# A change to a kernel

A Trainium2 kernel in raw Bass. Each change is traced through the code before it is run; then its result is given, and at the end why.

## The inputs

The reference program's inputs, by name, type and shape:

~~~text
x: float32 [32, 128, 128]
ctx_1024: float32 [32, 128, 128]
mask_BxS2_if1: int32 [32, 128]
mask_BxS2_ik1: int32 [32, 128]
L0_xattn_W0: float32 [128, 128]
L0_xattn_W1: float32 [128, 128]
L0_ffn_router_w: float32 [8, 128]
L0_ffn_w1: float32 [8, 512, 128]
L0_ffn_b1: float32 [8, 512]
L0_ffn_w2: float32 [8, 128, 512]
L0_ffn_b2: float32 [8, 128]
L1_xattn_Wq: float32 [128, 128]
L1_xattn_bq: float32 [128]
L1_xattn_Wk: float32 [128, 128]
L1_xattn_bk: float32 [128]
L1_xattn_Wv: float32 [128, 128]
L1_xattn_bv: float32 [128]
L1_xattn_Wp: float32 [128, 128]
L1_xattn_bp: float32 [128]
L1_ffn_router_w: float32 [8, 128]
L1_ffn_router_b: float32 [8]
L1_ffn_W: float32 [8, 128, 256]
L1_ffn_V: float32 [8, 128, 256]
L1_ffn_W_out: float32 [8, 256, 128]
L2_xattn_ln1_w: float32 [128]
L2_xattn_ln1_b: float32 [128]
L2_xattn_ln2_w: float32 [128]
L2_xattn_ln2_b: float32 [128]
L2_xattn_Wq: float32 [128, 1024]
L2_xattn_Wkv: float32 [128, 2048]
L2_xattn_Wo: float32 [1024, 128]
L2_ffn_gate_w: float32 [128, 8]
L2_ffn_gate_up_w: float32 [8, 128, 512]
L2_ffn_down_w: float32 [8, 256, 128]
L3_xattn_Wq_w: float32 [128, 128]
L3_xattn_Wq_b: float32 [128]
L3_xattn_Wk_w: float32 [128, 128]
L3_xattn_Wk_b: float32 [128]
L3_ffn_gate_w: float32 [128, 8]
L3_ffn_w1: float32 [8, 128, 512]
L3_ffn_b1: float32 [8, 512]
L3_ffn_w2: float32 [8, 512, 128]
L3_ffn_b2: float32 [8, 128]
~~~

## The kernel

This version passes the check below. Parts that the changes do not touch are left out, as marked.

~~~python
from contextlib import ExitStack
import concourse.bass as bass
from concourse import mybir
import numpy as np
ALU = mybir.AluOpType
ACT = mybir.ActivationFunctionType
AX = mybir.AxisListType
F32 = mybir.dt.float32
BF16 = mybir.dt.bfloat16
I32 = mybir.dt.int32
U32 = mybir.dt.uint32
F32R = mybir.dt.float32r
P = 128
B = 32
G = 4
NG = B // G
E = 8
H1 = 512
# ... lines 19 to 21 left out
FAR = 1.0e6
CAPACITY = 256
RSQRT_SEED = 1597463007.0
# ... lines 25 to 32 stand in the diff
    BIAS_AT[_n] = (_at, _w)
    _at += _w
BIAS_WIDTH = _at
ROUTER_B_AT = BIAS_WIDTH
BIAS_TOTAL = BIAS_WIDTH + P
# ... lines 38 to 40 left out
        self.counter, self.seen = counter, 0
# ... lines 42 to 49 left out
        self.counter.value = self.base + turns * len(self.names)
class Chain:
    def __init__(self, eng):
        self.eng = eng
    def link(self, ins=None):
        self.eng.drain()
class Counter:
    def __init__(self, sem):
        self.sem, self.value = sem, 0
# ... lines 59 to 69 left out
def build(nc, A, out):
    with ExitStack() as top:
        names = set()
        def sb_in(ctx, name, shape, dt=F32):
            while name in names:
                name += "_"
            names.add(name)
            return ctx.enter_context(nc.sbuf_tensor(name, shape, dt))
        def sb(name, shape, dt=F32):
            return sb_in(top, name, shape, dt)
        def counter(name):
            return Counter(top.enter_context(nc.semaphore(name)))
        ps = top.enter_context(nc.psum_tensor("psum_banks", [P, 8, 512], F32))
        bank = [ps[:, i, :] for i in range(8)]
        X = sb("x_rows", [P, B, P])
        XN = sb("normed_rows", [P, B, P])
# ... lines 86 to 95 stand in the diff
        iota8 = sb("iota8", [P, E])
# ... lines 97 to 103 stand in the diff
        LG = sb("logits", [P, B, E])
        POS = sb("slots", [P, 2, B], U32)
        SOURCE = sb("source_rows", [P, TILES_TOP2], U32)
        WT = sb("mix_weights", [P, 2, B])
        tile_expert = sb("tile_expert", [1, TILES_TOP2], I32)
        iota_tile = sb("iota_tile", [P, TILES_TOP2])
        iota_slot = sb("iota_slot", [P, P])
# ... lines 111 to 113 left out
        ys = nc.dram_tensor("expert_rows", [TILES_TOP2 * P, P], F32).ap()
        bias_dram = nc.dram_tensor("bias_split", [3, BIAS_TOTAL], BF16).ap()
# ... lines 116 to 130 left out
        pe_done = counter("pe_done")
        act_done = counter("act_done")
# ... lines 133 to 135 left out
        rows_loaded = counter("rows_loaded")
# ... lines 137 to 141 left out
        rows_here = counter("rows_here")
        sorted_in = [counter(f"sorted_in{i}") for i in range(4)]
# ... lines 144 to 155 stand in the diff
        weights_a = counter("weights_a")
        weights_b = counter("weights_b")
# ... lines 158 to 162 left out
        def group(t, g):
            return t[:, bass.ds(g * G, G), :]
# ... lines 165 to 170 stand in the diff
        def group_rows(name, i, w):
            at = (i * W + w) * G
            return A[name][at:at + G].rearrange("t p d -> p t d")
        with ExitStack() as ph:
# ... lines 175 to 182 left out
            def _(pool):
                for c in stream_counters:
                    pool.drain().then_inc(c[3].sem, 1)
                pool.memset(ident[:, :], 0.0).then_inc(pool_done.sem, 1)
# ... lines 187 to 205 left out
            def _(dve):
                for c in stream_counters:
                    dve.drain().then_inc(c[2].sem, 1)
# ... lines 209 to 211 left out
            def _(pe):
                for c in stream_counters:
                    pe.drain().then_inc(c[0].sem, 1)
            @block.scalar
            def _(act):
                for c in stream_counters:
                    act.drain().then_inc(c[1].sem, 1)
                for w in range(W):
                    act.dma_start(group(CT, w), group_rows("ctx_1024", 0, w)).then_inc(ctx_loaded[w].sem, 16)
                act.dma_start(wsmall[:, 0, :], A["L0_xattn_W0"]).then_inc(first_weights.sem, 16)
                act.dma_start(wsmall[:, 1, :], A["L0_xattn_W1"]).then_inc(first_weights.sem, 16)
        dve_done.value, pool_done.value = 1, 4
# ... lines 224 to 226 left out
        def load_the_rest(sp, bsp, mbf, mraw):
            def load(dst, src, by_element=False, c=loaded):
                sp.dma_start(dst, src, allow_slow_non_contiguous=by_element).then_inc(c.sem, 16)
                c.value += 16
# ... lines 231 to 235 left out
            for name, width in BIAS_PARTS:
                at = BIAS_AT[name][0] // P
                src = A[name] if len(A[name].shape) == 1 else A[name].rearrange("e f -> (e f)")
                load(braw[:, at:at + width // P], src.rearrange("(p c) -> p c", p=P), c=split_raw)
# ... lines 240 to 246 stand in the diff
                load(wraw[:, i, :], A[name])
            load(router[:, 1, :], A["L1_ffn_router_w"].rearrange("e h -> h e"), True)
            load(router[:, 2, :], A["L2_ffn_gate_w"])
            load(router[:, 3, :], A["L3_ffn_gate_w"])
            for i, name in enumerate(("L3_xattn_Wq_b", "L3_xattn_Wk_b", "L2_xattn_ln1_w", "L2_xattn_ln1_b",
                                      "L2_xattn_ln2_w", "L2_xattn_ln2_b")):
                load(cols[:, i:i + 1], A[name].rearrange("(p a) -> p a", a=1))
            sp.wait_ge(bias_split_made.sem, 3)
            for k in range(3):
                for name, width in BIAS_PARTS + [("router_b", P)]:
                    at = BIAS_AT.get(name, (ROUTER_B_AT,))[0]
                    sp.dma_start(bias_dram[k, at:at + width].rearrange("(p c) -> p c", p=P),
                                 bsp[:, k, at // P:(at + width) // P]).then_inc(bias_stored.sem, 16)
            sp.wait_ge(masks_split_made.sem, 1)
# ... lines 261 to 272 stand in the diff
            bits = work[:, 2, :].bitcast(I32)
            ch.link(dve.tensor_scalar(sq, var, EPS, None, ALU.add))
            dve.tensor_scalar(half, sq, -0.5, None, ALU.mult)
            ch.link(dve.tensor_scalar(bits, sq.bitcast(I32), 1, None, ALU.logical_shift_right))
            ch.link(dve.tensor_scalar(rstd.bitcast(I32), bits, -1.0, RSQRT_SEED, ALU.mult, ALU.add))
            for _ in range(3):
                ch.link(dve.tensor_tensor(sq, rstd, rstd, ALU.mult))
                ch.link(dve.tensor_tensor(sq, sq, half, ALU.mult))
                ch.link(dve.scalar_tensor_tensor(rstd, sq, 1.5, rstd, ALU.add, ALU.mult))
        def norm_all(dve, ch, st, src, dst, signal, free=None, here=None):
# ... lines 283 to 309 left out
        def combine(dve, ch, g, slots):
            for k in range(slots):
                for j in range(G):
                    t = g * G + j
                    xt = flat(X[:, bass.ds(t, 1), :])
# ... lines 315 to 360 left out
        def tail_act(act, g, i, S, tl, turn_bank):
            act.wait_ge(S.pe.sem, S.PE.at(i, "turn_tail"))
            act.copy(flat(tl["turned"][:, :, :]), turn_bank[:, :]).then_inc(S.act.sem, S.ACT.tick("tail_turned"))
# ... lines 364 to 380 left out
        def attention_0():
            with ExitStack() as ph:
# ... lines 383 to 476 left out
                def _(act):
                    def body(w, i, S, t):
                        g, A_, B_ = i * W + w, t["A"], t["B"]
                        act.wait_ge(S.pe.sem, S.PE.at(i, "turn_ctx"))
                        act.copy(flat(group(CTT, g)), A_[:, :]).then_inc(S.act.sem, S.ACT.tick("ctx_turned"))
# ... lines 482 to 484 left out
                        act.copy(t["keys"][:, 1, :], A_[:, :]).then_inc(S.act.sem, S.ACT.tick("keys_kept"))
                        yield
                        for h in range(2):
                            act.wait_ge(S.pe.sem, S.PE.at(i, f"turn_u{h}"))
                            act.copy(flat(t["uT"][:, :, :]), B_[:, :]).then_inc(S.act.sem, S.ACT.tick(f"u_turned{h}"))
# ... lines 490 to 496 left out
                            act.copy(flat(t["probsT"]), B_[:, :]).then_inc(S.act.sem, S.ACT.tick(f"p_turned{h}"))
# ... lines 498 to 502 left out
                def _(dve):
                    ch = Chain(dve)
                    def body(w, i, S, t):
                        g, A_ = i * W + w, t["A"]
                        for h in range(2):
# ... lines 508 to 516 left out
                            for j in range(G):
                                dst, add = (t["u"][:, j, :], t["u"][:, j, :]) if h == 0 else (x_tile(g)(j), t["xu"][:, j, :])
# ... lines 519 to 529 left out
                        tail_norms(dve, ch, i, SS, st, T)
                        weave(tail_dve(dve, ch, i * W + w, i, SS[w], T[w]["tl"], T[w]["A"]) for w in range(W))
# ... lines 532 to 537 stand in the diff
                oh = sb_in(ph, "one_hot", [P, 2, B, E])
                ohb = sb_in(ph, "one_hot_bf", [P, B, E], BF16)
# ... lines 540 to 572 left out
                def _(pool):
                    def eight(i, s, first):
                        pool.wait_ge(tiles_marked.sem, i + (marked0 + 1))
                        pool.tensor_tensor(hot_tile[:, s, :, :], hot_tile[:, s, :, :].bitcast(F32),
                                           pair_row[:, :, :].rearrange("p b k -> p (b k)")[:, bass.ds(i * EIGHT, EIGHT)].unsqueeze(2).to_broadcast([P, EIGHT, n_tiles]),
                                           ALU.mult).then_inc(pairs_made.sem, 1)
                    eights(pool, eight)
                dv, pv, av = dve_done.value, pe_done.value, act_done.value
                @block.vector
                def _(dve):
# ... lines 583 to 595 left out
                    if top == 2:
                        dve.tensor_tensor(ohb[:, :, :], oh[:, 0, :, :], oh[:, 1, :, :], ALU.add).then_inc(dve_done.sem, 1)
                        dve.tensor_tensor(expo[:, :, 0], MX[:, :, 1], MX[:, :, 0], ALU.subtract).then_inc(dve_done.sem, 1)
                    else:
                        dve.tensor_copy(ohb[:, :, :], oh[:, 0, :, :]).then_inc(dve_done.sem, 1)
                        dve.tensor_tensor(expo[:, :, :], LG[:, :, :], MX[:, :, 0:1].to_broadcast([P, B, E]), ALU.subtract).then_inc(dve_done.sem, 1)
                    dve.wait_ge(pe_done.sem, pv + 1)
# ... lines 603 to 637 left out
                    ch.link(dve.scalar_tensor_tensor(slot_row[:, :], slot_tile[:, :], -float(P), slots, ALU.mult, ALU.add))
                    eights(dve, eight)
                    if not capacity:
                        ch.link(dve.tensor_tensor(tcmp[:, 0:n_tiles, :], iota_tile[0:1, 0:n_tiles].unsqueeze(2).to_broadcast([1, n_tiles, E]),
# ... lines 642 to 648 stand in the diff
                    if top == 2:
                        ch.link(dve.tensor_scalar(tmp[:, :, 0], expo[:, :, 1], 1.0, None, ALU.add))
                        ch.link(dve.reciprocal(WT[:, 0, :], tmp[:, :, 0]))
                        ch.link(dve.tensor_tensor(WT[:, 1, :], WT[:, 0, :], expo[:, :, 1], ALU.mult))
                        if capacity:
                            dve.tensor_tensor(WT[:, :, :], WT[:, :, :], keep[:, :, :], ALU.mult)
                    else:
                        ch.link(dve.tensor_reduce(tmp[:, :, 0], expo[:, :, :], AX.X, ALU.add))
                        dve.reciprocal(WT[:, 0, :], tmp[:, :, 0])
                @block.scalar
                def _(act):
                    act.wait_ge(dve_done.sem, dv + 2)
                    if top == 2:
                        act.activation(expo[:, :, 1], expo[:, :, 0], ACT.Exp).then_inc(act_done.sem, 1)
# ... lines 663 to 673 stand in the diff
                    pe.matmul(bank[0][:, 0:B * E], tri[:, :], ohb[:, :, :].rearrange("p b e -> p (b e)"), start=True, stop=True)
# ... lines 675 to 689 stand in the diff
                            ins = pe.matmul(bank[7][:, 0:n_tiles], hot_row[:, s, r, :], hot_tile[:, s, r, :], start=first and s == 0 and r == 0, stop=True, skip_group_check=True)
                        ins.then_inc(pairs_summed.sem, 1)
# ... lines 692 to 699 stand in the diff
        def experts(layer):
# ... lines 701 to 721 stand in the diff
                        for u in range(UNROLL):
                            step(q * UNROLL + (2 + u), (2 + u) % UNROLL)
                    for k in range(n_tiles - 2, n_tiles + 1):
                        step(k, k % UNROLL)
                def exists(j):
# ... lines 727 to 739 stand in the diff
                        if j >= 4:
                            pool.wait_ge(rows_turned.sem, j + (rows_turned.value - 3))
# ... lines 742 to 752 stand in the diff
                                pe.wait_ge(sorted_in[u].sem, sorted_in[u].value + 16 * (j // 4 + 1))
# ... lines 754 to 862 stand in the diff
        def gather_group(pool, g, top):
            for t in range(g * G, (g + 1) * G):
                for k in range(top):
                    dst = (XN, Y1)[k]
                    pool.indirect_dma_start(dst[:, t, :], None, ys, bass.IndirectOffsetOnAxis(ap=POS[:, k, t:t + 1], axis=0)).then_inc(gathered[g % 2].sem, 16)
# ... lines 868 to 872 left out
                c.value += 16 * G * top * NG // 2
            rows_here.value += NG
# ... lines 875 to 881 stand in the diff
                        (W2[:, 0:E * 256].rearrange("p (c d) -> p c d", d=P), A["L1_ffn_W_out"].rearrange("e (c p) d -> p (e c) d", p=P))]
            elif layer == 2:
# ... lines 884 to 890 stand in the diff
            done.value += 16 * len(srcs)
        def combine_and_store(top):
            with nc.Block() as block:
# ... lines 894 to 904 left out
                def _(sp):
                    with sp.Fori(0, NG) as g:
                        sp.wait_ge(combined.sem, g + 1)
                        sp.dma_start(out[bass.ds(g * G, G), :, :].rearrange("t p d -> p t d"), group(X, g)).then_inc(stored.sem, 16)
# ... lines 909 to 918 left out
        def attention_1(top_before):
            with ExitStack() as ph:
# ... lines 921 to 946 left out
                def _(dve):
# ... lines 948 to 952 left out
                    def soft_heads(i, S, t, src, name, at):
                        dst, red = t[name], t["red"]
                        dve.wait_ge(S.pe.sem, S.PE.at(i, name))
                        ch.link(dve.tensor_reduce(red[:, at, :], heads(src), AX.X, ALU.max))
                        dve.tensor_tensor(heads(dst), heads(src), wide(red[:, at, :]), ALU.subtract).then_inc(S.dve.sem, S.DVE.tick(f"{name}_less"))
# ... lines 958 to 961 left out
                        dve.tensor_tensor(heads(dst), heads(dst), wide(red[:, at + 1, :]), ALU.mult).then_inc(S.dve.sem, S.DVE.tick(f"{name}_soft"))
                        yield
                    def body(w, i, S, t):
# ... lines 965 to 968 left out
                        dve.tensor_tensor(t["kvm"][:, :, P:VX], B_[:, 0:G].unsqueeze(2).to_broadcast([P, G, 16]),
                                          blocks[:, P:VX].unsqueeze(1).to_broadcast([P, G, 16]), ALU.mult).then_inc(S.dve.sem, S.DVE.tick("kv_masked"))
# ... lines 971 to 975 left out
                        dve.tensor_tensor(o, o, t["q"], ALU.add).then_inc(S.dve.sem, S.DVE.tick("o"))
# ... lines 977 to 992 left out
                def _(act):
                    def body(w, i, S, t):
                        g, A_, B_ = i * W + w, t["A"], t["B"]
                        def keep(step, name, dst):
                            act.wait_ge(S.pe.sem, S.PE.at(i, step))
                            act.copy(flat(t[dst][:, :, :]), B_[:, :]).then_inc(S.act.sem, S.ACT.tick(name))
# ... lines 999 to 1017 left out
                def _(pe):
# ... lines 1019 to 1025 left out
                    def body(w, i, S, t):
# ... lines 1027 to 1029 left out
                        biased(A_, 1, t["ctx"], wsmall[:, 3, :]).then_inc(S.pe.sem, S.PE.tick("k"))
                        biased(B_, 2, t["ctx"], wsmall[:, 4, :]).then_inc(S.pe.sem, S.PE.tick("v"))
# ... lines 1032 to 1037 left out
                        biased(A_, 0, t["uT"], wsmall[:, 2, :]).then_inc(S.pe.sem, S.PE.tick("q"))
# ... lines 1039 to 1057 left out
                        yield
                        pe.wait_ge(S.act.sem, S.ACT.at(i, "o_turned"))
                        biased(A_, 3, t["uT"], wsmall[:, 5, :]).then_inc(S.pe.sem, S.PE.tick("proj"))
                        yield
                        yield from tail_pe(pe, i, S, t["tl"], 1, B_, A_)
                    with pe.Fori(0, TURNS) as i:
                        weave(body(w, i, SS[w], T[w]) for w in range(W))
                close_streams(SS, ctx=True)
# ... lines 1066 to 1072 stand in the diff
                T = [{"u": sb_in(ph, "u_rows2", [P, G, P]), "c": sb_in(ph, "ctx_normed", [P, G, P]),
                      "A": bank[2 * w], "B": bank[2 * w + 1]} for w in range(W)]
# ... lines 1075 to 1098 left out
                def _(pe):
                    def body(w, i, S, t):
                        for src, b_, step, normed in (("c", t["A"], "turn_c", "c"), ("u", t["B"], "turn_l", "l")):
                            pe.wait_ge(S.dve.sem, S.DVE.at(i, normed))
                            pe.wait_ge(S.act.sem, turn_before(S.ACT, i))
                            turn_group(pe, b_, tile_in(t[src])).then_inc(S.pe.sem, S.PE.tick(step))
# ... lines 1105 to 1108 left out
                def _(act):
                    def body(w, i, S, t):
                        for b_, dst, step, kept, at in ((t["A"], 0, "turn_c", "c_kept", 2), (t["B"], P, "turn_l", "l_kept", 4)):
                            act.wait_ge(S.pe.sem, S.PE.at(i, step))
                            act.activation(KVT[:, bass.ds((i * W + w) * G, G), dst:dst + P], b_[:, :].rearrange("p (j d) -> p j d", d=P), ACT.Identity, scale=cols[:, at:at + 1],
                                           bias=cols[:, at + 1:at + 2]).then_inc(S.act.sem, S.ACT.tick(kept))
# ... lines 1115 to 1119 left out
        def attention_2():
            with ExitStack() as ph:
                wqk = carve(SETA2, 2048, [P, HEADS, P])
                wvo = carve(flat(Y1[:, :, :]), 2048, [P, HEADS, P])
                raw = {"q_k_v": flat(Y1[:, 0:24, :]), "o": flat(XN[:, 24:32, :])}
# ... lines 1125 to 1135 left out
                with nc.Block() as block:
                    p0, a0 = pe_done.value, act_done.value
                    @block.sync
                    def _(sp):
                        sp.dma_start(raw["q_k_v"][:, 0:INNER], A["L2_xattn_Wq"]).then_inc(weights_x.sem, 16)
                        sp.dma_start(raw["q_k_v"][:, INNER:3 * INNER], A["L2_xattn_Wkv"]).then_inc(weights_x.sem, 16)
                        sp.dma_start(raw["o"].rearrange("p (c d) -> p c d", d=P), A["L2_xattn_Wo"].rearrange("(c p) d -> p c d", p=P)).then_inc(weights_x.sem, 16)
                    @block.tensor
                    def _(pe):
                        pe.wait_ge(weights_x.sem, 48)
                        for k in range(6):
                            for c in range(4):
                                ins = pe.transpose(bank[k][:, c * P:(c + 1) * P], raw["q_k_v"][:, (4 * k + c) * P:(4 * k + c + 1) * P], ident[:, :])
                            ins.then_inc(pe_done.sem, 1)
                        pe.wait_ge(act_done.sem, a0 + 6)
                        for k in range(8):
# ... lines 1152 to 1158 left out
                            ins.then_inc(pe_done.sem, 1)
                    @block.scalar
                    def _(act):
                        for k in range(6):
                            act.wait_ge(pe_done.sem, p0 + k + 1)
                            act.copy(turned[:, k * 512:(k + 1) * 512], bank[k][:, :]).then_inc(act_done.sem, 1)
                        for k in range(8):
                            act.wait_ge(pe_done.sem, p0 + 6 + k + 1)
                            dst = (wqk if k < 4 else wvo)[:, :, :].rearrange("p (q i r) d -> p q i r d", q=2, r=2)[:, k % 4 // 2, :, k % 2, :]
# ... lines 1168 to 1179 left out
                PARTS = ((0, 0), (0, 1), (1, 0))
# ... lines 1181 to 1202 left out
                def _(pool):
                    def copy(b, s):
                        y = flat(KVT[:, bass.ds(b, 1), :])
                        pool.tensor_copy(yparts[:, 2 * s, :], y)
                        pool.tensor_copy(flat(ycopy[:, :, :]), y)
                        pool.drain()
                        pool.tensor_tensor(yparts[:, 2 * s + 1, :], y, yparts[:, 2 * s, :].bitcast(F32), ALU.subtract).then_inc(pool_done.sem, 1)
# ... lines 1210 to 1216 left out
                def pe_step(pe, b, s, u, m):
                    par = u % 2
                    b2, u2 = batch_unit(b, u, 2)
# ... lines 1220 to 1275 left out
                def act_step(act, b, s, u, m):
# ... lines 1277 to 1290 left out
                    if there(m + 2):
                        act.wait_ge(dve_done.sem, at(D, m, "max"))
                        for h in range(4):
                            ins = act.activation(probs[:, par, h, :], bank[S_BANKS[par] + h // 2][:, (h % 2) * 256:(h % 2 + 1) * 256], ACT.Exp,
                                                 bias=nmax[:, par, h:h + 1], accum_out=sums[:, par, h:h + 1])
                    signal(act, ACs, act_done, "exp", ins)
                    keep(m - 1, "mixed", Z_BANK, flat(mixed[:, (u + 1) % 2, :, :]), "mixed_kept")
                def add_rows(dve, b, m):
                    dve.wait_ge(pe_done.sem, at(PEs, m - 1, "out"))
                    xt = flat(X[:, bass.ds(b - 1, 1), :])
# ... lines 1301 to 1366 left out
        def attention_3(top_before):
            SCALE = float(P) ** -0.5
            with ExitStack() as ph:
# ... lines 1370 to 1445 left out
                def _(dve):
                    ch = Chain(dve)
                    def body(w, i, S, t):
# ... lines 1449 to 1457 left out
                        for j in range(G):
                            xt = x_tile(g)(j)
# ... lines 1460 to 1502 left out
~~~

## The check

Each version is built for the chip and then run in the instruction-level simulator with its race detector on. The run must end, and the outputs must be finite and agree with the reference within bounds. A version can fail by a data race, a semaphore race, a deadlock, NaN or inf, wrong values, a read of memory that it has not written, or a refusal by the build. The simulator fills memory that was never written with NaN and refuses most reads of bytes that still belong to an earlier tile. The race detector takes semaphore waits and drains, with what follows from them, as order. Queue order serves between TensorE's matmuls and transposes, except in the row-tile case below; on another engine it does not order a compute instruction's write after an earlier compute instruction's read, whatever the distance. It also counts as data races, when nothing orders them, two engines on one PSUM bank and 32-partition quadrant, reads included; two matmuls from different row tiles of one tiling mode into one bank and quadrant; and two Pool instructions in which different Q7 cores both read or both write the same 16 partitions, the cores being counted from each operand's start partition. A wait on an engine's compute instruction covers its earlier compute instructions. Most reads of SBUF or PSUM bytes last written under another tensor's name are refused, padding included.

## Change 1, to the kernel above

~~~diff
--- before.py
+++ after.py
@@ -25,8 +25,8 @@
 TILES_TOP2 = (2 * B * P + E * (P - 1)) // P + 1
 TILES_TOP1 = (B * P + E * (P - 1)) // P + 1
 TILES_CAP = E * CAPACITY // P
-BIAS_PARTS = [("L0_ffn_b1", E * H1), ("L3_ffn_b1", E * H1), ("L0_ffn_b2", E * P), ("L3_ffn_b2", E * P),
-              ("L1_xattn_bq", P), ("L1_xattn_bk", P), ("L1_xattn_bv", P), ("L1_xattn_bp", P)]
+HB = H1 + H1 // P
+BIAS_PARTS = [("L1_xattn_bq", P), ("L1_xattn_bk", P), ("L1_xattn_bv", P), ("L1_xattn_bp", P)]
 BIAS_AT = {}
 _at = 0
 for _n, _w in BIAS_PARTS:
@@ -86,10 +86,10 @@
         Y1 = sb("gathered_rows", [P, B, P])
         CT = sb("ctx_rows", [P, B, P])
         CTT = sb("ctx_turned", [P, B, P])
-        SETA1 = sb("expert_w1_a", [P, E * H1])
+        SETA1 = sb("expert_w1_a", [P, E * HB])
         SETA2 = sb("expert_w2_a", [P, E * H1])
-        SETB = sb("expert_w_b", [P, 2 * E * H1])
-        SETB1, SETB2 = SETB[:, 0:E * H1], SETB[:, E * H1:2 * E * H1]
+        SETB = sb("expert_w_b", [P, E * HB + E * H1])
+        SETB1, SETB2 = SETB[:, 0:E * HB], SETB[:, E * HB:E * HB + E * H1]
         ident = sb("ident", [P, P])
         tri = sb("tri", [P, P], BF16)
         ones = sb("ones", [P, P], BF16)
@@ -97,7 +97,8 @@
         blocks = sb("head_blocks", [P, P + 16])
         wsmall = sb("wsmall", [P, 8, P])
         router = sb("router", [P, 4, E])
-        rows3 = sb("bias_rows", [3, 2 * E * P + 4 * P + P], BF16)
+        rows3 = sb("bias_rows", [3, 4 * P + P], BF16)
+        late_b1 = sb("expert_b1_late", [P, E * H1 // P])
         cols = sb("bias_cols", [P, 6])
         MX = sb("top_logits", [P, B, E])
         IX = sb("top_experts", [P, B, E])
@@ -144,12 +145,12 @@
         expert_out = [counter(f"expert_out{i}") for i in range(4)]
         rows_turned = counter("rows_turned")
         hidden_made = counter("hidden_made")
-        hidden_turned = counter("hidden_turned")
         expert_made = counter("expert_made")
         rows_turned_kept = counter("rows_turned_kept")
         gates_kept = counter("gates_kept")
+        weights_placed = counter("weights_placed")
+        b2_loaded = counter("b2_loaded")
         hidden_kept = counter("hidden_kept")
-        hidden_turned_kept = counter("hidden_turned_kept")
         expert_kept = counter("expert_kept")
         combined = counter("combined")
         stored = counter("stored")
@@ -165,6 +166,7 @@
         def flat(ap):
             return ap.rearrange("p a d -> p (a d)")
         wraw = Y1[:, 0:6, :]
+        b1raw = flat(Y1[0:2 * E * H1 // P, 6:7, :])
         NBC = BIAS_TOTAL // P
         braw = sb("bias_raw", [P, NBC])
         mask_i = flat(XN[0:1, :, :]).bitcast(I32)
@@ -240,7 +242,10 @@
             load(braw[0:E, NBC - 1:NBC], A["L1_ffn_router_b"].rearrange("(e a) -> e a", a=1), c=split_raw)
             for m, name in enumerate(("mask_BxS2_if1", "mask_BxS2_ik1")):
                 load(mraw[:, m, :], A[name].rearrange("b (q c) -> (b q) c", c=B), c=split_raw)
-            sp.dma_start(SETB1[:, :].rearrange("p (c h) -> p c h", h=P), A["L0_ffn_w1"].rearrange("e (c p) h -> p (e c) h", p=P)).then_inc(weights_b.sem, 16)
+            for i, name in enumerate(("L0_ffn_b1", "L3_ffn_b1")):
+                n = E * H1 // P
+                load(b1raw[i * n:(i + 1) * n, :], A[name].rearrange("e (c f) -> (e c) f", f=P))
+            sp.dma_start(SETB1[:, 0:E * H1].rearrange("p (c h) -> p c h", h=P), A["L0_ffn_w1"].rearrange("e (c p) h -> p (e c) h", p=P)).then_inc(weights_b.sem, 16)
             sp.dma_start(SETB2[:, :].rearrange("p (e f) -> p e f", e=E), A["L0_ffn_w2"].rearrange("e h f -> h e f")).then_inc(weights_b.sem, 16)
             for i, name in enumerate(("L1_xattn_Wq", "L1_xattn_Wk", "L1_xattn_Wv", "L1_xattn_Wp",
                                       "L3_xattn_Wq_w", "L3_xattn_Wk_w")):
@@ -261,12 +266,10 @@
             sp.dma_start(mask_dram[1, :].rearrange("(p c) -> p c", p=P), mbf[:, 1, :]).then_inc(bias_stored.sem, 16)
             bias_stored.value = 16 * (3 * (len(BIAS_PARTS) + 1) + 1)
             sp.wait_ge(bias_stored.sem, bias_stored.value)
-            at = BIAS_AT["L0_ffn_b2"][0]
-            sp.dma_start(rows3[:, :], bias_dram[:, at:at + 2 * E * P + 5 * P]).then_inc(rows_loaded.sem, 16)
+            sp.dma_start(rows3[:, :], bias_dram[:, :]).then_inc(rows_loaded.sem, 16)
             sp.wait_ge(loaded.sem, loaded.value)
         rows_loaded.value, weights_b.value = 16, 32
-        R_B2 = {"L0": 0, "L3": E * P}
-        R_SMALL = 2 * E * P
+        R_SMALL = 0
         R_ROUTER = R_SMALL + 4 * P
         def norm_scales(ch, dve, var, rstd, work):
             half, sq = work[:, 0, :], work[:, 1, :]
@@ -532,6 +535,7 @@
                 close_streams(SS, ctx=True)
         attention_0()
         EIGHT = 8
+        TURNED = 19
         def route(layer, top, capacity):
             n_tiles = {0: TILES_TOP2, 1: TILES_CAP, 2: TILES_TOP2, 3: TILES_TOP1}[layer]
             with ExitStack() as ph:
@@ -642,7 +646,7 @@
                                                   small[0:1, 1, :].unsqueeze(1).to_broadcast([1, n_tiles, E]), ALU.is_ge))
                         ch.link(dve.tensor_reduce(tsum[:, 0:n_tiles], tcmp[:, 0:n_tiles, :], AX.X, ALU.add))
                         dve.tensor_scalar(tile_expert[:, 0:n_tiles], tsum[:, 0:n_tiles], float(E - 1), None, ALU.min)
-                    dve.wait_ge(pe_done.sem, pv + 2 + (18 if layer == 0 else 0))
+                    dve.wait_ge(pe_done.sem, pv + 2 + (TURNED if layer == 0 else 0))
                     dve.tensor_copy(SOURCE[:, 0:n_tiles], bank[7][:, 0:n_tiles])
                     dve.wait_ge(act_done.sem, av + 1)
                     ch.link()
@@ -663,11 +667,17 @@
                     else:
                         act.activation(expo[:, :, :], expo[:, :, :], ACT.Exp).then_inc(act_done.sem, 1)
                     if layer == 0:
-                        for i in range(18):
+                        for i in range(TURNED):
                             act.wait_ge(pe_done.sem, pv + 2 + i)
-                            n = 256 if i == 17 else 512
-                            dst = (SETA1, SETA2, flat(wsmall[:, 2:8, :]))[i // 8]
-                            act.copy(dst[:, (i % 8) * 512:(i % 8) * 512 + n], bank[2 + i % 6][:, 0:n]).then_inc(act_done.sem, 1)
+                            if i == 18:
+                                n = E * H1 // P
+                                act.copy(SETA1[:, :].rearrange("p (e f) -> p e f", f=HB)[:, :, H1:HB],
+                                         bank[2 + i % 6][:, 0:n].rearrange("p (e c) -> p e c", e=E))
+                                act.copy(late_b1[:, :], bank[2 + i % 6][:, n:2 * n]).then_inc(act_done.sem, 1)
+                            else:
+                                n, step = 256 if i == 17 else 512, HB if i < 8 else 512
+                                dst = (SETA1, SETA2, flat(wsmall[:, 2:8, :]))[i // 8]
+                                act.copy(dst[:, (i % 8) * step:(i % 8) * step + n], bank[2 + i % 6][:, 0:n]).then_inc(act_done.sem, 1)
                 @block.tensor
                 def _(pe):
                     pe.wait_ge(dve_done.sem, dv + 1)
@@ -675,15 +685,19 @@
                     pe.matmul(bank[1][:, 0:B * E], ones[:, :], ohb[:, :, :].rearrange("p b e -> p (b e)"), start=True, stop=True).then_inc(pe_done.sem, 1)
                     if layer == 0:
                         pe.wait_ge(weights_b.sem, weights_b.value)
-                        for i in range(18):
+                        for i in range(TURNED):
                             if i >= 6:
                                 pe.wait_ge(act_done.sem, av + 2 + i - 6)
-                            raw = (SETB1, SETB2, flat(wraw[:, :, :]))[i // 8]
-                            for j in range(2 if i == 17 else 4):
-                                c = (i % 8) * 4 + j
-                                ins = pe.transpose(bank[2 + i % 6][:, j * P:(j + 1) * P], raw[:, c * P:(c + 1) * P], ident[:, :])
+                            if i == 18:
+                                n = 2 * E * H1 // P
+                                ins = pe.transpose(bank[2 + i % 6][:, 0:n], b1raw[:, :], ident[0:n, 0:n])
+                            else:
+                                raw = (SETB1, SETB2, flat(wraw[:, :, :]))[i // 8]
+                                for j in range(2 if i == 17 else 4):
+                                    c = (i % 8) * 4 + j
+                                    ins = pe.transpose(bank[2 + i % 6][:, j * P:(j + 1) * P], raw[:, c * P:(c + 1) * P], ident[:, :])
                             ins.then_inc(pe_done.sem, 1)
-                        pe.wait_ge(act_done.sem, av + 2 + 17)
+                        pe.wait_ge(act_done.sem, av + 2 + TURNED - 1)
                     def eight(i, s, first):
                         pe.wait_ge(pairs_made.sem, i + (pairs0 + 1))
                         for r in range(EIGHT):
@@ -692,8 +706,8 @@
                     eights(pe, eight)
                     pe.drain().then_inc(pe_done.sem, 1)
             dve_done.value += 2
-            pe_done.value += 2 + (18 if layer == 0 else 0)
-            act_done.value += 1 + (18 if layer == 0 else 0)
+            pe_done.value += 2 + (TURNED if layer == 0 else 0)
+            act_done.value += 1 + (TURNED if layer == 0 else 0)
             rows_stored.value += 16
             for c in (tiles_marked, pairs_made, pairs_summed):
                 c.value += PAIRS // EIGHT
@@ -701,21 +715,29 @@
             n_tiles = {0: TILES_TOP2, 1: TILES_CAP, 2: TILES_TOP2, 3: TILES_TOP1}[layer]
             W1, W2 = (SETA1, SETA2) if layer in (0, 2) else (SETB1, SETB2)
             gated = layer in (1, 2)
+            fixed = layer == 1
             NC = 2 if gated else 4
+            WIDE = H1 if gated else HB
+            PARTS = 2
             UNROLL = 4
             with ExitStack() as ph:
                 xr = sb_in(ph, "tile_rows", [P, 4, P])
                 xt = sb_in(ph, "tile_turned", [P, 2, P])
-                hid = sb_in(ph, "hidden", [P, 2, NC * P])
-                gat = sb_in(ph, "gate", [P, 2, 256])
-                hidT = sb_in(ph, "hidden_turned_sb", [P, 2, NC * P])
+                w1 = sb_in(ph, "tile_w1", [P, UNROLL, WIDE])
+                gat = sb_in(ph, "gate", [P, 2, 2 * P])
+                hidT = sb_in(ph, "hidden", [P, 2, NC * P])
                 yo = sb_in(ph, "expert_rows_sb", [P, 4, P])
-                b1 = sb_in(ph, "expert_b1", [3, E * H1], BF16)
-                b1_here = rows_loaded.value + 16
+                b2 = sb_in(ph, "expert_b2", [P, E * P])
                 block = ph.enter_context(nc.Block())
+                b2_here = b2_loaded.value + 16
+                weights_here = {0: None, 1: weights_b, 2: weights_a, 3: weights_b}[layer]
                 def tile_of(rows, j):
                     return rows.rearrange("(t p) d -> t p d", p=P)[bass.ds(j, 1), :, :].rearrange("a p d -> (a p) d")
                 def run(eng, step):
+                    if fixed:
+                        for k in range(-2, n_tiles + 1):
+                            step(k, k % UNROLL)
+                        return
                     for k in range(-2, 2):
                         step(k, k % UNROLL)
                     with eng.Fori(0, (n_tiles - 4) // UNROLL) as q:
@@ -727,13 +749,30 @@
                     return not isinstance(j, int) or 0 <= j < n_tiles
                 def beyond(j, n):
                     return not isinstance(j, int) or j >= n
+                def hidden_bank(s, half):
+                    return bank[2 + 2 * (s % 2) + half]
+                def expert_of(eng, j):
+                    if fixed:
+                        return j // 2
+                    return eng.value_load(tile_expert[0:1, bass.ds(j, 1)], min_val=0, max_val=E - 1)
                 @block.sync
                 def _(sp):
                     if not gated:
-                        at, width = BIAS_AT[f"L{layer}_ffn_b1"]
-                        sp.dma_start(b1[:, :], bias_dram[:, at:at + width]).then_inc(rows_loaded.sem, 16)
+                        sp.dma_start(b2[:, :], A[f"L{layer}_ffn_b2"].rearrange("(o e) f -> o (e f)", o=1).to_broadcast([P, E * P])).then_inc(b2_loaded.sem, 16)
                     if layer in (0, 2):
                         load_expert_weights(sp, layer + 1)
+                    def store(j, s):
+                        sp.wait_ge(expert_kept.sem, j + (expert_kept.value + 1))
+                        sp.dma_start(tile_of(ys, j), yo[:, s, :]).then_inc(expert_out[s].sem, 16)
+                    if fixed:
+                        for j in range(n_tiles):
+                            store(j, j % UNROLL)
+                    else:
+                        with sp.Fori(0, n_tiles // UNROLL) as q:
+                            for u in range(UNROLL):
+                                store(q * UNROLL + u, u)
+                    for s in range(4):
+                        sp.wait_ge(expert_out[s].sem, expert_out[s].value + 16 * (n_tiles // 4))
                 @block.gpsimd
                 def _(pool):
                     for j in range(n_tiles):
@@ -742,11 +781,8 @@
                         pool.indirect_dma_start(xr[:, j % 4, :], None, xn, bass.IndirectOffsetOnAxis(ap=SOURCE[:, j:j + 1], axis=0)).then_inc(sorted_in[j % 4].sem, 16)
                 @block.tensor
                 def _(pe):
-                    if not gated:
-                        pe.wait_ge(rows_loaded.sem, b1_here)
-                    if layer:
-                        done = weights_a if layer == 2 else weights_b
-                        pe.wait_ge(done.sem, done.value)
+                    if weights_here:
+                        pe.wait_ge(weights_here.sem, weights_here.value)
                     def turn_rows(j, u):
                         if exists(j):
                             if isinstance(j, int):
@@ -754,109 +790,98 @@
                             else:
                                 pe.wait_ge(sorted_in[u].sem, (j - u) * 4 + (sorted_in[u].value + 16))
                             pe.transpose(bank[u % 2][:, 0:P], xr[:, u, :], ident[:, :]).then_inc(rows_turned.sem, 1)
-                    def expert_of(j):
-                        if layer == 1 or not exists(j):
-                            return None
-                        return pe.value_load(tile_expert[0:1, bass.ds(j, 1)], min_val=0, max_val=E - 1)
-                    def hidden(j, u, e):
+                    def hidden(j, u):
                         if exists(j):
-                            if layer == 1:
-                                off = (j // 2) * H1 if isinstance(j, int) else (j - u % 2) * (H1 // 2)
-                            else:
-                                off = e * H1
                             pe.wait_ge(rows_turned_kept.sem, j + (rows_turned_kept.value + 1))
-                            out_ = bank[2 + u % 2]
-                            ins = pe.matmul(out_[:, :], xt[:, u % 2, :], W1[:, bass.ds(off, H1)], start=True, stop=gated)
-                            if not gated:
-                                ins = pe.matmul(out_[:, :], ones[0:3, :], b1[:, bass.ds(off, H1)], start=False, stop=True)
-                            ins.then_inc(hidden_made.sem, 1)
-                    def turn_hidden(j, u):
+                            if not fixed:
+                                pe.wait_ge(weights_placed.sem, j + (weights_placed.value + 1))
+                            for n in range(4):
+                                c = (n + 2) % 4 if fixed else n
+                                w = W1[:, (j // 2) * H1 + c * P:(j // 2) * H1 + (c + 1) * P] if fixed else w1[:, u, c * P:(c + 1) * P]
+                                ins = pe.matmul(hidden_bank(u, n // 2)[:, n % 2 * P:(n % 2 + 1) * P], w, xt[:, u % 2, :], start=True, stop=True)
+                                if n % 2:
+                                    ins.then_inc(hidden_made.sem, 1)
+                    def rows_out(j, u):
                         if exists(j):
+                            off = expert_of(pe, j) * (NC * P)
                             pe.wait_ge(hidden_kept.sem, j + (hidden_kept.value + 1))
-                            for c in range(NC):
-                                ins = pe.transpose(bank[4 + u % 2][:, c * P:(c + 1) * P], hid[:, u % 2, c * P:(c + 1) * P], ident[:, :])
-                            ins.then_inc(hidden_turned.sem, 1)
-                    def rows_out(j, u, e):
-                        if exists(j):
-                            if layer == 1:
-                                off = (j // 2) * NC * P if isinstance(j, int) else (j - u % 2) * (NC * P // 2)
-                            else:
-                                off = e * (NC * P)
-                            pe.wait_ge(hidden_turned_kept.sem, j + (hidden_turned_kept.value + 1))
                             if beyond(j, 2):
                                 pe.wait_ge(expert_kept.sem, j + (expert_kept.value - 1))
                             out_ = bank[6 + u % 2]
                             for c in range(NC):
                                 ins = pe.matmul(out_[:, 0:P], hidT[:, u % 2, c * P:(c + 1) * P], W2[:, bass.ds(off + c * P, P)],
-                                                start=(c == 0), stop=(gated and c == NC - 1))
-                            if not gated:
-                                ins = pe.matmul(out_[:, 0:P], ones[0:3, :], rows3[:, bass.ds(e * P + R_B2[f"L{layer}"], P)], start=False, stop=True)
+                                                start=(c == 0), stop=(c == NC - 1))
                             ins.then_inc(expert_made.sem, 1)
                     def step(k, u):
-                        if u == 2:
-                            known.clear()
                         turn_rows(k + 2, (u + 2) % 4)
-                        hidden(k + 1, (u + 1) % 4, known[(u + 1) % 4] if (u + 1) % 4 in known else expert_of(k + 1))
-                        if u in (2, 3):
-                            known[(u + 3) % 4] = expert_of(k - 1)
-                        if u != 1:
-                            known[(u + 2) % 4] = expert_of(k + 2)
-                        turn_hidden(k, u)
-                        rows_out(k - 1, (u + 3) % 4, known[(u + 3) % 4] if (u + 3) % 4 in known else expert_of(k - 1))
-                    known = {}
+                        hidden(k + 1, (u + 1) % 4)
+                        rows_out(k, u)
                     run(pe, step)
+                def slot_is_free(eng, j, s):
+                    if isinstance(j, int):
+                        if j >= 4:
+                            eng.wait_ge(expert_out[s].sem, expert_out[s].value + 16 * (j // 4))
+                    else:
+                        eng.wait_ge(expert_out[s].sem, (j - s) * 4 + expert_out[s].value)
                 @block.scalar
                 def _(act):
-                    def store(j, s):
+                    def step(k, u):
+                        j, s = k + 1, (u + 1) % 4
                         if exists(j):
-                            act.wait_ge(expert_kept.sem, j + (expert_kept.value + 1))
-                            act.dma_start(tile_of(ys, j), yo[:, s, :]).then_inc(expert_out[s].sem, 16)
-                    def step(k, u):
-                        store(k - 2, (u + 2) % 4)
-                        j, s = k + 1, (u + 1) % 2
-                        if exists(j):
-                            act.wait_ge(hidden_made.sem, j + (hidden_made.value + 1))
                             if gated:
-                                half = 256 if layer == 1 else 0
-                                act.activation(gat[:, s, :], bank[2 + s][:, half:half + 256], ACT.Silu).then_inc(gates_kept.sem, 1)
+                                act.wait_ge(hidden_made.sem, j * PARTS + (hidden_made.value + 1))
+                                act.activation(gat[:, s % 2, :], hidden_bank(s, 0)[:, 0:2 * P], ACT.Silu).then_inc(gates_kept.sem, 1)
                             else:
-                                act.activation(hid[:, s, :], bank[2 + s][:, :], ACT.Gelu).then_inc(hidden_kept.sem, 1)
+                                for c in range(NC):
+                                    if c % 2 == 0:
+                                        act.wait_ge(hidden_made.sem, j * PARTS + (hidden_made.value + 1 + c // 2))
+                                    ins = act.activation(hidT[:, s % 2, c * P:(c + 1) * P], hidden_bank(s, c // 2)[:, c % 2 * P:(c % 2 + 1) * P], ACT.Gelu, bias=w1[:, s, H1 + c:H1 + c + 1])
+                                ins.then_inc(hidden_kept.sem, 1)
+                        j, s = k - 1, (u + 3) % 4
+                        if gated and exists(j):
+                            act.wait_ge(expert_made.sem, j + (expert_made.value + 1))
+                            slot_is_free(act, j, s)
+                            act.copy(yo[:, s, :], bank[6 + s % 2][:, 0:P]).then_inc(expert_kept.sem, 1)
                     run(act, step)
-                    store(n_tiles - 1, 3)
-                    for s in range(4):
-                        act.wait_ge(expert_out[s].sem, expert_out[s].value + 16 * (n_tiles // 4))
                 @block.vector
                 def _(dve):
+                    if weights_here:
+                        dve.wait_ge(weights_here.sem, weights_here.value)
+                    if layer == 3:
+                        dve.tensor_copy(W1[:, :].rearrange("p (e f) -> p e f", f=HB)[:, :, H1:HB], late_b1[:, :].rearrange("p (e c) -> p e c", e=E))
+                        dve.drain()
+                    if not gated:
+                        dve.wait_ge(b2_loaded.sem, b2_here)
                     def step(k, u):
-                        j, s = k + 2, u % 2
+                        j, s = k - 1, (u + 3) % 4
+                        if not gated and exists(j):
+                            off = expert_of(dve, j) * P
+                            dve.wait_ge(expert_made.sem, j + (expert_made.value + 1))
+                            slot_is_free(dve, j, s)
+                            dve.tensor_tensor(yo[:, s, :], bank[6 + s % 2][:, 0:P], b2[:, bass.ds(off, P)], ALU.add).then_inc(expert_kept.sem, 1)
+                        j, s = k + 2, (u + 2) % 4
                         if exists(j):
+                            if not fixed:
+                                off = expert_of(dve, j) * WIDE
                             dve.wait_ge(rows_turned.sem, j + (rows_turned.value + 1))
-                            dve.tensor_copy(xt[:, s, :], bank[s][:, 0:P]).then_inc(rows_turned_kept.sem, 1)
+                            dve.tensor_copy(xt[:, s % 2, :], bank[s % 2][:, 0:P]).then_inc(rows_turned_kept.sem, 1)
+                            if not fixed:
+                                dve.tensor_copy(w1[:, s, :], W1[:, bass.ds(off, WIDE)]).then_inc(weights_placed.sem, 1)
                         j, s = k + 1, (u + 1) % 2
                         if gated and exists(j):
                             dve.wait_ge(gates_kept.sem, j + (gates_kept.value + 1))
-                            half = 0 if layer == 1 else 256
-                            dve.tensor_tensor(hid[:, s, :], bank[2 + s][:, half:half + 256], gat[:, s, :], ALU.mult).then_inc(hidden_kept.sem, 1)
-                        j, s = k, u % 2
-                        if exists(j):
-                            dve.wait_ge(hidden_turned.sem, j + (hidden_turned.value + 1))
-                            dve.tensor_copy(hidT[:, s, :], bank[4 + s][:, 0:NC * P]).then_inc(hidden_turned_kept.sem, 1)
-                        j, s = k - 1, (u + 3) % 4
-                        if exists(j):
-                            dve.wait_ge(expert_made.sem, j + (expert_made.value + 1))
-                            if isinstance(j, int):
-                                if j >= 4:
-                                    dve.wait_ge(expert_out[s].sem, expert_out[s].value + 16 * (j // 4))
-                            else:
-                                dve.wait_ge(expert_out[s].sem, (j - s) * 4 + expert_out[s].value)
-                            dve.tensor_copy(yo[:, s, :], bank[6 + s % 2][:, 0:P]).then_inc(expert_kept.sem, 1)
+                            dve.wait_ge(hidden_made.sem, j * PARTS + (hidden_made.value + 2))
+                            dve.tensor_tensor(hidT[:, s, :], hidden_bank(s, 1)[:, 0:2 * P], gat[:, s, :], ALU.mult).then_inc(hidden_kept.sem, 1)
                     run(dve, step)
-            for c in (rows_turned, hidden_made, hidden_turned, expert_made, rows_turned_kept, hidden_kept, hidden_turned_kept, expert_kept):
+            for c in (rows_turned, expert_made, rows_turned_kept, hidden_kept, expert_kept):
                 c.value += n_tiles
+            hidden_made.value += PARTS * n_tiles
             if gated:
                 gates_kept.value += n_tiles
             else:
-                rows_loaded.value += 16
+                b2_loaded.value += 16
+            if not fixed:
+                weights_placed.value += n_tiles
             for s in range(4):
                 sorted_in[s].value += 16 * (n_tiles // 4)
                 expert_out[s].value += 16 * (n_tiles // 4)
@@ -875,7 +900,7 @@
         def load_expert_weights(sp, layer):
             W1, W2 = (SETA1, SETA2) if layer in (0, 2) else (SETB1, SETB2)
             done = weights_a if layer in (0, 2) else weights_b
-            w1v = W1[:, :].rearrange("p (e f) -> p e f", e=E)
+            w1v = W1[:, 0:E * H1].rearrange("p (e f) -> p e f", e=E)
             if layer == 1:
                 srcs = [(w1v[:, :, 0:256], A["L1_ffn_W"].rearrange("e d f -> d e f")),
                         (w1v[:, :, 256:512], A["L1_ffn_V"].rearrange("e d f -> d e f")),
@@ -884,7 +909,7 @@
                 srcs = [(w1v, A["L2_ffn_gate_up_w"].rearrange("e d f -> d e f")),
                         (W2[:, 0:E * 256].rearrange("p (c d) -> p c d", d=P), A["L2_ffn_down_w"].rearrange("e (c p) d -> p (e c) d", p=P))]
             else:
-                srcs = [(w1v, A["L3_ffn_w1"].rearrange("e d f -> d e f")),
+                srcs = [(W1[:, :].rearrange("p (e f) -> p e f", f=HB)[:, :, 0:H1], A["L3_ffn_w1"].rearrange("e d f -> d e f")),
                         (W2[:, :].rearrange("p (c d) -> p c d", d=P), A["L3_ffn_w2"].rearrange("e (c p) d -> p (e c) d", p=P))]
             for dst, src in srcs:
                 sp.dma_start(dst, src).then_inc(done.sem, 16)
@@ -1066,7 +1091,7 @@
                 close_gathers(top_before)
         HEADS, HD = 16, 64
         INNER = HEADS * HD
-        KVT = SETB[:, :].rearrange("p (b k) -> p b k", k=2 * P)
+        KVT = SETB[:, 0:B * 2 * P].rearrange("p (b k) -> p b k", k=2 * P)
         def attention_2_norms(top_before):
             with ExitStack() as ph:
                 SS = streams(pe=["turn_c", "turn_l"], act=["c_kept", "l_kept"], dve=["c", "l"], tail=False)
~~~

### Trace

1. Hunks, in order.
 - Constants: `HB` = 516; `BIAS_PARTS` keeps four entries.
 - `SETA1`, `SETB1` widen to 4128 columns and `SETB` to 8224. `rows3` shrinks to [3, 640]; `late_b1` is new.
 - Semaphores: two "hidden_turned" counters go; `weights_placed` and `b2_loaded` come.
 - `b1raw` lies in `Y1`, slot 6, partitions 0 to 63, with two loads.
 - The `rows3` DMA takes all of `bias_dram`; `R_SMALL` = 0.
 - `TURNED` = 19 replaces 18, with a bias transpose in bank 2.
 - `experts`: hidden is made already turned in banks 2 to 5, weights are staged in `w1`, b2 is added on Vector, stores move to SP, and layer 1 is unrolled.
 - `load_expert_weights` and `KVT` take explicit widths.

2. Bias rows. `BIAS_AT` runs 0, 128, 256, 384; `ROUTER_B_AT` = 512 and `BIAS_TOTAL` = 640. `rows3` is 4·128+128 = 640, the shape of `bias_dram[:, :]`. `R_ROUTER` = 512 agrees, and `NBC-1` = 4 is 512//128. `bias_stored.value` is still derived from `len(BIAS_PARTS)`. Closed.

3. Space. Persistent: +128 (SETA1), +128 (SETB), +128 (late_b1), −4096 (rows3), −320 (`braw`). In the experts phase, `hid` 4096 and `b1` 8192 go, while `w1` 4·516·4 = 8256 and `b2` 4096 come, a net +64. The sum falls.

4. Layer 0 turning. Is every count moved from 18 to 19? PE increments `pe_done` once for the ones matmul, 19 times for turns and once on the drain: pv+21, which Vector awaits as `pv + 2 + TURNED`. Act reaches av+1+19 = av+20, and PE awaits `av + 2 + TURNED - 1` = av+20. At i = 18 bank 2 is reused after i = 12: PE waits av+14, which is Exp plus copies 0..12. The two copies at i = 18 carry one increment on the second, which covers the first. The closing increments use `TURNED`. Closed.

5. Bias transpose shape. `b1raw` is [64, 128], the identity slice [64, 64], the output [128, 64]. Row e·4+c of L0 becomes column e·4+c, and `"p (e c) -> p e c"` places it at e·516+512+c. Columns 32..63 go to `late_b1`. The loads use `loaded`, which SP awaits in full, as for `wraw`. Whether anything else uses `Y1` slot 6 during attention 0 is in lines left out; no printed line does.

6. SETA1 layout. Expert i's four chunks land at i·516..i·516+511 through `step` = `HB`. Together with the bias all 516 columns are written before `dve.tensor_copy(w1[:, s, :], W1[:, bass.ds(off, WIDE)])`. In layer 2 `WIDE` is 512, matching `w1v` over `W1[:, 0:E * H1]`. In layer 3 the DMA writes 0:H1 of each 516, and Vector writes the rest from `late_b1` after waiting for weights_b, then drains. No hole is read.

7. Hidden arithmetic. The Trainium skill's TensorE page gives `lhsT.T @ rhs`: w is [d, h], xt is [d, row], and the output is [h, row], the orientation `rows_out` needs as stationary. The Gelu bias `w1[:, s, H1+c:H1+c+1]` is one value per partition h. For layer 1, `c = (n + 2) % 4` puts columns 256..511 in half 0, which takes Silu; the old code had `half = 256` for that layer. Layer 2 keeps 0..255 in half 0. Each matmul is a single start/stop on disjoint columns, so clearing the bank's bits loses nothing.

8. Loop ranges. n_tiles is 72, 16, 72, 40, all divisible by 4. Dynamic k covers 2..n−3, with k = −2..1 before and n−2..n after. Vector's j = k+2 reaches n−1 at k = n−3; the tail stops it through `exists`. Its j = k−1 reaches n−1 at k = n. Slots (u+3)%4 and (u+2)%4 equal j%4.

9. PSUM reuse, middle trip k = 10, not gated. `hidden(11)` writes banks 4 and 5, last used by tile 9. Has Act read them? `rows_out(9)` in PE's step 9 waited for `hidden_kept` ≥ 10, so tile 9 is kept. While PE writes bank 5, Act reads only bank 4, after `hidden_made` 23; c = 2 waits for 24. In gated layers Vector's product follows `gates_kept`, so `hidden_kept` covers both readers. Banks 6 and 7: `rows_out(10)` waits for `expert_kept` ≥ 9, so tile 8 is copied out. Banks 0 and 1: `turn_rows(12)` follows `hidden(10)`, which waited for `rows_turned_kept` 11. Closed.

10. SBUF slots at k = 10.
 - `xt`: tile 12 overwrites tile 10; `rows_turned` 13 follows `hidden(10)` on PE.
 - `hidT`: tile 11 overwrites tile 9; `hidden_made` for 11 comes after `rows_out(9)`.
 - `gat`: `hidden_made` for 11 comes after PE's wait on `hidden_kept` for 9, so Vector has read the old gate.
 - `w1`: tile 12 overwrites tile 8, whose bias columns Act reads. Does anything hold Vector for Act? Vector first waited for `expert_made` 10, set by `rows_out(9)`, which waited for `hidden_kept` 10 from Act. That covers tile 8.
 - Act reads the new bias only after `hidden_made`, and PE waited for `weights_placed`.

11. `yo` and SP. Vector or Act waits `expert_out[s]` to base + 16·(j//4) before writing, and SP stores after `expert_kept` j+1. Tile j+4's store cannot be issued until j's store is complete, so only one DMA per semaphore is in flight; the skill's DMA page warns about two. SP ends with waits on all four. `expert_kept` is incremented by Act in gated layers and Vector otherwise, one engine per block.

12. Deadlock at k. Vector waits for `expert_made` of k−1, from PE step k−1, which needs `xt` and `w1` placed by Vector step k−2 for tile k, hidden kept for k−1 and tile k−3 copied out, besides the gathered rows of tile k+1. Gated, the hidden of k−1 is kept in Vector step k−2. Vector's later wait, hidden of k+1, needs PE step k, whose `rows_turned_kept` and `weights_placed` came in Vector step k−1. Act's gate of k+1 needs PE step k, which follows `rows_out(k-1)`; that needs tile k−3 copied, Act step k−2. No cycle, and the first trips wait for less.

13. b2. [1, 1024] is broadcast over 128 partitions; Vector waits `b2_here`, 16 then 32. `off` = e·128 on Vector. The add has one PSUM and one SBUF input, which is legal. Dropping the `rows_loaded` increments in experts leaves its value at 16, consistent with a single DMA.

14. Weight waits. Layer 0 needs none, since SETA was filled in route and SP now loads SETB, whose raw contents PE consumed there. `weights_here.value` for layer 2 is `weights_a`, not the `weights_b` that SP raises in that block. `KVT` is cut to 8192 of 8224 columns so the rearrange divides.

15. Registers. Vector now makes up to two `value_load`s per trip, eight in a loop body; PE makes four. How the builder allocates and frees them is not shown, so this is a residual risk only.

16. Weighing. No fault is found. The riskiest new access is Vector's rewrite of `w1` under Act's bias read, closed by `dve.wait_ge(expert_made.sem, j + (expert_made.value + 1))` through PE's `hidden_kept` wait. What remains unseen is register use on Vector and the left-out users of `Y1` and `SETA1`. The forecast is a pass.

Verdict before the run: it passes the check (chance of passing: 80 in 100).

### Result

The version failed with a semaphore race.

~~~text
SemaphoreRace: The program ends on core 0 but no engine of the core is ordered after these semaphore increments. Wait for each on core 0 before the program ends (a plain Pool drain also waits for Pool's own DMAs):
  semaphore $141 rows_loaded: SP (I-189) (incremented it to 16)
~~~

## Trying a fix

The message names `$141 rows_loaded`, incremented to 16 by SP as I-189, with no engine ordered after it. Only `sp.dma_start(rows3[:, :], bias_dram[:, :])` in `load_the_rest` brings it to 16. Before the change, `experts(0)` added 16 more and PE waited for `b1_here` = 16 + 16 = 32, which also covered the first DMA. The change removed that wait with the b1 load; the closing wait in `load_the_rest` counts only `loaded`. `b2_loaded` has its own wait, so it does not repeat the slip. A repair must wait for 16 before the program ends, best before `rows3` is used in attention 1. SP's wait directly after the DMA does both, if the block's end orders PE after SP, as `wraw` already relies on; a PE wait would serve too, but SP owns the load.

~~~diff
--- before.py
+++ after.py
@@ -268,4 +268,5 @@
             sp.wait_ge(bias_stored.sem, bias_stored.value)
             sp.dma_start(rows3[:, :], bias_dram[:, :]).then_inc(rows_loaded.sem, 16)
+            sp.wait_ge(rows_loaded.sem, 16)
             sp.wait_ge(loaded.sem, loaded.value)
         rows_loaded.value, weights_b.value = 16, 32
~~~

The DMA raises `rows_loaded` from 0 to 16, and SP now waits for exactly that full count, so the reported increment has an engine after it. The wait follows its own DMA, whose source was already awaited through `bias_stored`, so no deadlock arises. No count or space changes. The message lists no other semaphore; the remaining risk is a wrong value or another fault reported only after this one, in the rewritten expert phase. Chance of passing: 88 in 100.

The patched version passed the check.

The run confirms that no unordered increment is left; the patched version was not run on a chip. The patch cures the fault. That the block's end orders PE after SP, and that attention 1 uses `rows3`, rest on left-out lines and are likely, not shown. No printed line shows another place to mend.

## Why change 1 failed

The rule that decides is the one in the message: some engine must be ordered after a DMA's increment, here that of the `rows3` load, before the program ends. Until the change, PE's wait in `experts(0)` protected these lines, because 32 needs the full 16 of both loads.

The Trainium skill's DMA page says that only the full 16 means all data landed, so an unwaited read may be stale on a chip. With the load issued far earlier, whether one would be is not run.

The trace in hindsight. Step 13 went wrong. It closed with "Dropping the `rows_loaded` increments in experts leaves its value at 16, consistent with a single DMA". That balances the producer's count and assumes some consumer still waits for it. Step 1 never listed the removed `pe.wait_ge(rows_loaded.sem, b1_here)`, and step 14 treated the weight waits in the same hunk without asking what else the removed wait covered.

The printed diff held the clue: the `b1_here` line and the wait on it are both minus lines, and no plus line waits on `rows_loaded`. Asking which engine is ordered after the increment would have put a semaphore race ahead of a pass.

Step 10's `w1` argument through `expert_made` holds only for the ungated layers; in layer 2 Act does not read `w1`, and `rows_turned` orders PE's earlier read. The counts in step 4 stand; in step 3 the net +64 holds for the ungated layers only (the gated ones gain 2048), and the sum still falls.

To carry over. When a change deletes a semaphore wait, with or without the DMA beside it, list every other increment of that semaphore and find which remaining wait orders each one; a cumulative wait for 32 may have been the only fence for an earlier load.
